# A change to a kernel

A Trainium2 kernel in raw Bass. Each change is traced through the code before it is run; then its result is given, and at the end why.

## The inputs

The reference program's inputs, by name, type and shape:

~~~text
x: float32 [128, 64, 128]
ctx_1024: float32 [128, 64, 128]
mask_BxS2_ff1: float32 [128, 64]
mask_BxS2_bk0: bool [128, 64]
g_xattn: float32 [4]
g_ffn: float32 [4]
L0_xattn_Wq: float32 [1024, 128]
L0_xattn_Wk: float32 [256, 128]
L0_xattn_Wv: float32 [256, 128]
L0_xattn_Wo: float32 [128, 1024]
L0_ffn_W_qkv: float32 [128, 384]
L0_ffn_b_qkv: float32 [384]
L0_ffn_W_gate: float32 [128, 8]
L0_ffn_b_gate: float32 [8]
L0_ffn_W_experts: float32 [8, 128, 128]
L0_ffn_b_experts: float32 [8, 128]
L1_xattn_Wq: float32 [128, 128]
L1_xattn_bq: float32 [128]
L1_xattn_Wk: float32 [128, 128]
L1_xattn_bk: float32 [128]
L1_xattn_Wv: float32 [128, 128]
L1_xattn_bv: float32 [128]
L1_xattn_Wo: float32 [128, 128]
L1_xattn_bo: float32 [128]
L1_ffn_sg: float32 [352, 128]
L1_ffn_su: float32 [352, 128]
L1_ffn_sd: float32 [128, 352]
L1_ffn_rg: float32 [7, 352, 128]
L1_ffn_ru: float32 [7, 352, 128]
L1_ffn_rd: float32 [7, 128, 352]
L1_ffn_wr: float32 [7, 128]
L1_ffn_rb: float32 [7]
L2_xattn_rms_scale: float32 [128]
L2_xattn_q_w: float32 [4, 128, 32]
L2_xattn_kv_w: float32 [2, 1, 128, 32]
L2_xattn_out_w: float32 [4, 32, 128]
L2_ffn_Wr: float32 [128, 8]
L2_ffn_br: float32 [8]
L2_ffn_W1: float32 [8, 128, 512]
L2_ffn_W2: float32 [8, 512, 128]
L3_xattn_Wq: float32 [128, 1024]
L3_xattn_Wk: float32 [128, 1024]
L3_xattn_Wv: float32 [128, 1024]
L3_xattn_Wo: float32 [1024, 128]
L3_ffn_W_r: float32 [128, 128]
L3_ffn_W_k: float32 [128, 128]
L3_ffn_W_v: float32 [128, 128]
L3_ffn_mu_r: float32 [128]
L3_ffn_mu_k: float32 [128]
~~~

## The kernel

This version passes the check below. Parts that the changes do not touch are left out, as marked.

~~~python
import itertools
from contextlib import ExitStack
import concourse.bass as bass
from concourse import mybir
ALU = mybir.AluOpType
ACT = mybir.ActivationFunctionType
F32 = mybir.dt.float32
F32R = mybir.dt.float32r
U8 = mybir.dt.uint8
U32 = mybir.dt.uint32
BF16 = mybir.dt.bfloat16
AX_X = mybir.AxisListType.X
P = 128
B, S, D = 128, 64, 128
NT = B * S // P
GT = 256
TPG = GT // P
BPG = GT // S
NG = B * S // GT
PAIRS = NG // 2
# ... lines 21 to 27 left out
E_FF0 = 8
# ... lines 29 to 43 left out
SMALL_AT, _n = {}, 0
for _name, _w in SMALL:
    SMALL_AT[_name] = (_n, _n + _w)
# ... lines 47 to 52 left out
    SMALL_AT[_name] = (LATE_AT + 1024 * _i, LATE_AT + 1024 * (_i + 1))
# ... lines 54 to 58 left out
CHUNK = 8
# ... lines 60 to 64 left out
ROWS = E_FF2 * REGION
XG = 2
# ... lines 67 to 72 stand in the diff
        self.n, self.name, self.order, self.uses = n, name, order, uses
        self.body_banks = body_banks
        self.heads, self.scale, self.cross = heads, scale, cross
        self.experts, self.top = experts, top
# ... lines 77 to 83 stand in the diff
        return (self.front if item in self.front else self.body).index(item)
def stages(text):
# ... lines 86 to 89 left out
        kind = name.rstrip("0123456789.")
# ... lines 91 to 93 left out
def make_layers():
    attention = {"T": 2, "A": 2}
    narrow = {"T": 2, "A": 1}
    l0x = Layer(0, "l0x", stages(
# ... lines 98 to 105 stand in the diff
    l1f = Layer(3, "l1f", [], {}, (0, 1, 2, 3), experts=E_FF1, top=2)
    l2x = Layer(4, "l2x", stages(
# ... lines 108 to 110 left out
    l3x = Layer(6, "l3x", stages(
        "T0- S0 T1- F+ P0 S1 Q2+ N0 Q0+ A0- K2+ P1 Q1+ A1- V2+ N1 K0+ W0- Q3+ K3+ L++ V0+ W1- M++ V3+ K1+ V1+"),
        attention, (6, 7), 16, 64 ** -0.5, True)
    l3f = Layer(7, "l3f", stages("KF L++ F+ M++ RF VF"), {}, (0, 1, 2))
    return [l0x, l0f, l1x, l1f, l2x, l2f, l3x, l3f]
class Group:
    def __init__(self, layer, pair, par):
        self.layer, self.pair, self.par = layer, pair, par
# ... lines 119 to 121 left out
    def back(self, n):
        return self.ahead(-n)
    def tile(self, t):
        return self.pair * (2 * TPG) + (self.par * TPG + t)
# ... lines 126 to 128 left out
        self.sem, self.per, self.base, n = sem, per, {}, self.credit
        for layer in layers:
# ... lines 131 to 133 left out
    def after(self, g, k):
        per = self.per[g.layer.name]
        return g.pair * (2 * per) + (self.base[g.layer.n] + g.par * per + k + 1)
# ... lines 137 to 140 left out
        for layer in layers:
# ... lines 142 to 150 left out
        self.slots, self.uses, self.base = slots, uses, base
        assert 2 * uses % len(slots) == 0
        self.total = NG * uses // len(slots)
    def bank(self, g, u):
        return self.slots[(g.par * self.uses + u) % len(self.slots)]
    def count(self, g, u):
        n = g.par * self.uses + u
        per_pair = 2 * self.uses // len(self.slots)
        return g.pair * per_pair + (self.base[self.slots[n % len(self.slots)]] + n // len(self.slots) + 1)
def build(nc, x_in, ctx_in, ctxT_in, mask1_in, mask2_in, small_in, late_in, w1_in, w2_in, out):
    layers = make_layers()
    L0X, L0F, L1X, L1F, L2X, L2F, L3X, L3F = layers
    base = {b: CREDIT for b in range(8)}
    bank_base = []
    for layer in layers:
        bank_base.append(dict(base))
        layer.front_ring = Ring((4, 5), len(layer.front), dict(base))
        layer.body_ring = Ring(layer.body_banks, len(layer.body), dict(base))
# ... lines 169 to 172 left out
        for ring in rings:
# ... lines 174 to 176 left out
    ctx = ExitStack()
    with ctx:
        def sb(name, shape, dt=F32):
            return ctx.enter_context(nc.sbuf_tensor(name, shape, dt))
        def step(name, **per):
            return Step(ctx.enter_context(nc.semaphore(name)), layers, per)
        def dma_step(name, **per):
            return DmaStep([ctx.enter_context(nc.semaphore(f"{name}{i}")) for i in range(2)], layers, per)
        ps = ctx.enter_context(nc.psum_tensor("ps", [P, 8, 512], F32))
        x_sb = sb("x_sb", [P, NT, D])
        small = sb("small", [P, SMALL_W])
        tgate = sb("tgate", [P, 8])
# ... lines 189 to 195 left out
        kT = sb("kT", [P, 2, GT])
        vsmall = sb("vsmall", [P, 2, BPG * 8 * 18])
        o_sb = sb("o_sb", [P, TPG, D])
        acc = sb("acc", [P, 2, TPG, D])
# ... lines 200 to 208 left out
        negmax = sb("negmax", [P, TPG, 16])
        den = sb("den", [P, TPG, 32])
        sm, rv = den[:, :, 0:16], den[:, :, 16:32]
        route = sb("route", [P, 8, TPG * 8])
        cmp_gt = sb("cmp_gt", [P, TPG, 8, 8])
# ... lines 214 to 220 stand in the diff
        with ExitStack() as shared:
            def sb_shared(name, shape):
                return shared.enter_context(nc.sbuf_tensor(name, shape, F32))
            arena_b = sb_shared("arena_b", [P, 8192])
            arena_a = sb_shared("arena_a", [P, 8192])
            probs = sb_shared("probs", [P, 2, TPG, 16 * S])
            pT = sb_shared("pT", [P, TPG, 8, P])
            oT = sb_shared("oT", [P, TPG, 8, P])
# ... lines 229 to 278 left out
        def w(name):
            a, b = SMALL_AT[name]
            return small[:, a:b]
        filled = [ctx.enter_context(nc.semaphore(f"filled{b}")) for b in range(8)]
        drained = [ctx.enter_context(nc.semaphore(f"drained{b}")) for b in range(8)]
        att = dict(l0x=2, l0f=2, l1x=2, l2x=2, l3x=2)
        all2 = dict(att, l3f=2)
        s_stats = step("s_stats", **dict(all2, l2x=4))
        s_aggr = step("s_aggr", **{k: 7 for k in all2})
        s_veps = step("s_veps", **dict({k: 1 for k in all2}, l2x=3))
# ... lines 289 to 295 stand in the diff
        s_mx = step("s_mx", **att)
        s_masked = step("s_masked", l1x=2, l2x=2)
# ... lines 298 to 311 stand in the diff
            return ctx.enter_context(nc.semaphore(name))
        m_iota, m_const, m_self = sem("m_iota"), sem("m_const"), sem("m_self")
# ... lines 314 to 335 left out
        s_small = ctx.enter_context(nc.semaphore("s_small"))
        s_bv = ctx.enter_context(nc.semaphore("s_bv"))
        s_ones = ctx.enter_context(nc.semaphore("s_ones"))
        s_swap = ctx.enter_context(nc.semaphore("s_swap"))
        s_rest = ctx.enter_context(nc.semaphore("s_rest"))
        s_x0 = ctx.enter_context(nc.semaphore("s_x0"))
        s_x = ctx.enter_context(nc.semaphore("s_x"))
        s_m1 = ctx.enter_context(nc.semaphore("s_m1"))
        s_m2 = ctx.enter_context(nc.semaphore("s_m2"))
        s_w1 = ctx.enter_context(nc.semaphore("s_w1"))
        s_hi = ctx.enter_context(nc.semaphore("s_hi"))
        s_lo = ctx.enter_context(nc.semaphore("s_lo"))
        s_late = ctx.enter_context(nc.semaphore("s_late"))
# ... lines 349 to 354 stand in the diff
        s_scale = ctx.enter_context(nc.semaphore("s_scale"))
        s_out = ctx.enter_context(nc.semaphore("s_out"))
        s_ready = ctx.enter_context(nc.semaphore("s_ready"))
        steps = [s_stats, s_aggr, s_veps, s_rstd, s_xn, s_rope, s_mx, s_masked, s_sub,
                 s_exp, s_sum, s_rv, s_probs, s_route, s_rexp, s_acc, s_mix, s_relu, s_upd, s_rank, s_res]
        ident = w("ident")
# ... lines 361 to 363 left out
        def v_heads(layer, par):
            nc2 = 2 if layer is L0X else 8
            arena = arena_a[:, par * 4096:par * 4096 + BPG * nc2 * S]
            return arena.rearrange("p (b c k) -> p b c k", b=BPG, k=S)
# ... lines 368 to 374 stand in the diff
            return vsmall[:, par, :].rearrange("p (b c e) -> p b c e", b=BPG, e=18)
        def v_rope(par):
# ... lines 377 to 407 left out
        def bank(b, n=512):
            return ps[:, b, 0:n]
# ... lines 410 to 413 left out
        def traverse(eng, do, start, top2, top1, unrolled=()):
            for layer in layers:
# ... lines 416 to 436 left out
                with eng.Fori(0, count) as pair:
                    at = Group(layer, pair, 0).ahead(first)
# ... lines 439 to 444 left out
        def _(sp):
# ... lines 446 to 462 left out
            sp.dma_start(small[:, FIRST_W:SMALL_W], small_in[:, FIRST_W:SMALL_W]).then_inc(s_rest, 16)
# ... lines 464 to 466 left out
            sp.dma_start(bv_col[:, :], small_in[0:1, a:b].rearrange("a n -> n a")).then_inc(s_bv, 16)
            def load_mask(dst, src, sem, n0, n1):
# ... lines 469 to 472 left out
            def start(layer):
                if layer is L0F:
                    sp.wait_ge(s_zero, 2)
# ... lines 476 to 481 stand in the diff
                    load_mask(masked, mask2_in, s_m2, 0, NT)
            def do(layer, item, g):
                if item == ("L", 0) and layer.cross:
                    if layer is L2X:
                        sp.wait_ge(s_xn.sem, s_xn.after(g.back(2), 3))
                        sp.dma_start(ctx_sb[:, g.par, :, :],
                                     ctx_v[:, bass.ds(g.tile(0), TPG), :]).then_inc(s_ctx.sem(g), 16)
                    else:
                        u = len(layer.front) - 1
                        back = g.back(2)
                        sp.wait_ge(drained[layer.front_ring.bank(back, u)], layer.front_ring.count(back, u))
# ... lines 493 to 500 stand in the diff
                    sp.wait_ge(s_upd.sem, s_upd.after(g, 0))
                    sp.dma_start(out_v[:, bass.ds(g.tile(0), TPG), :],
                                 x_sb[:, bass.ds(g.tile(0), TPG), :]).then_inc(s_out, 16)
            def load_tile(i):
                if i >= XG:
                    sp.wait_ge(m_tx, i - XG + 1)
                row = sp.value_load(table[0:1, 0, i:i + 1], min_val=0, max_val=ROWS - GT)
                sp.dma_start(xg[:, i % XG, :, :],
                             scr[bass.ds(row, GT), :].rearrange("(t p) d -> p t d", p=P)).then_inc(m_x[i % XG], 16)
# ... lines 510 to 518 left out
            def load_rows(i):
                if i >= XG1:
                    sp.wait_ge(n_tx, i - XG1 + 1)
                row = sp.value_load(table1[0][0:1, i:i + 1], min_val=0, max_val=ROWS1 - GT)
# ... lines 523 to 587 left out
        def _(pool):
# ... lines 589 to 599 left out
            pool.wait_ge(s_const, 3)
            def start(layer):
# ... lines 602 to 607 stand in the diff
                    pool.wait_ge(n_back, 1)
# ... lines 609 to 628 left out
            def gather_pair(n):
# ... lines 630 to 632 left out
                for k, t in itertools.product(range(2), range(TPG)):
                    at = k * NT + n * TPG + t
# ... lines 635 to 689 left out
            def do(layer, item, g):
                if item == ("L", 0):
# ... lines 692 to 694 left out
                    pool.wait_ge(s_xn.sem, s_xn.after(g.back(1), n - 1))
                    pool.tensor_tensor(rstd[:, 0:n], veps[:, 0:n], neghalf[:, 0:n],
                                       ALU.pow).then_inc(s_rstd.sem, 1)
                    if layer is L3X and g.tile(0) // TPG + 1 < NG:
# ... lines 699 to 708 stand in the diff
                    n = TPG * layer.experts
# ... lines 710 to 716 stand in the diff
                    pool.tensor_tensor(pr, pr, rv[:, t, 0:nh].unsqueeze(2).to_broadcast([P, nh, S]),
                                       ALU.mult).then_inc(s_probs.sem, 1)
            traverse(pool, do, start, top2, dispatch, unrolled=(L2X, L3X))
        @block.tensor
        def _(pe):
            def take(ring, g, u):
                b = ring.bank(g, u)
                pe.wait_ge(drained[b], ring.count(g, u) - 1)
                return b
            def wait_drained(ring, g, u):
                pe.wait_ge(drained[ring.bank(g, u)], ring.count(g, u))
            def last_uses(layer, kinds):
                return [v for v, item in enumerate(layer.front) if item[0] in kinds][-2:]
            def mm(o, lhsT, rhs, start=True, stop=True):
                return nc.tensor.matmul(o, lhsT, rhs, start=start, stop=stop, skip_group_check=True)
            def start(layer):
                if layer is L0X:
                    pe.wait_ge(s_small, 16)
                    pe.wait_ge(s_swap, 32)
# ... lines 736 to 741 stand in the diff
                    for b in range(8):
# ... lines 743 to 748 left out
            def front(layer, item, g):
# ... lines 750 to 791 left out
                elif kind == "V":
                    src = cT if layer.cross else xT
# ... lines 794 to 801 left out
                elif kind == "G":
                    ne = layer.experts
                    for t in range(TPG):
                        last = mm(o[:, t * ne:(t + 1) * ne], xT[:, t * P:(t + 1) * P], w(layer.name + "_wg"))
                elif kind == "C":
# ... lines 807 to 815 stand in the diff
                for j in range(2):
                    wait_drained(ring, g, ut + j)
                banks = [take(ring, g, u + j) for j in range(2)]
                pe.sem_inc(s_ready, 1)
                n = 2 if layer is L0X else 8
                for c, half, hb in itertools.product(range(n), range(2), range(2)):
                    rows = slice(half * S, (half + 1) * S)
                    to = slice((half ^ hb) * S, ((half ^ hb) + 1) * S)
                    w0, heads = 512 // n, 8 // n
                    last = mm(bank(banks[half])[to, c * w0:(c + 1) * w0],
                              v_heads(layer, g.par)[rows, 2 * t + hb, c, :],
# ... lines 827 to 836 stand in the diff
                    return
                u = layer.use(item) if kind != "S" else None
                xT = xcT[:, g.par, 0:GT]
                if kind == "S":
# ... lines 841 to 843 left out
                    if t == 0:
                        for v in last_uses(layer, ("Q", "K", "QK")):
# ... lines 846 to 852 stand in the diff
                        for half in range(2):
                            for hb in range(2):
# ... lines 855 to 859 left out
                    if layer is L2X:
                        pe.sem_inc(s_ready, 1)
# ... lines 862 to 866 left out
                    if layer in (L0X, L3X):
                        pe.sem_inc(s_ready, 1)
                        for c in range(8):
                            for half in range(2):
                                rows = slice(half * S, (half + 1) * S)
                                for hb in range(2):
                                    last = mm(o[hb * S:(hb + 1) * S, half * 512 + c * S:half * 512 + (c + 1) * S],
                                              qT[rows, g.par, c, t * P + hb * S:t * P + (hb + 1) * S],
                                              k_heads(g.par)[rows, c // 4 if layer is L0X else c, 2 * t + hb, :])
# ... lines 876 to 883 stand in the diff
                    for j in range(layer.uses["T"]):
                        b = take(ring, g, u + j)
                        for i in range(min(4, nchunk)):
                            c = 4 * j + i
# ... lines 888 to 893 stand in the diff
                    if t == 0:
                        for v in last_uses(layer, ("V",)):
                            wait_drained(fr, g, v)
# ... lines 897 to 899 left out
                    for j in range(layer.uses["A"]):
# ... lines 901 to 905 left out
                        if layer is L2X:
                            for c in range(2):
                                last = mm(o[:, c * 132:(c + 1) * 132], pT[:, t, c, :],
# ... lines 909 to 917 stand in the diff
                    wait_drained(ring, g, layer.use(("A", t)))
                    b = take(ring, g, u)
                    nc.tensor.transpose(bank(b)[:, 0:P], o_sb[:, t, :], ident).then_inc(filled[b], 1)
                elif kind == "W":
                    t = item[1]
                    chunks = 8 if layer in (L0X, L3X) else 1
                    if chunks == 8:
                        for v in range(layer.uses["A"]):
                            wait_drained(ring, g, layer.use(("A", t)) + v)
                    else:
                        wait_drained(ring, g, layer.use(("X", t)))
# ... lines 929 to 1121 left out
        def _(act):
            def wait_filled(ring, g, u):
                b = ring.bank(g, u)
                act.wait_ge(filled[b], ring.count(g, u))
                return b
            def wait_drained(ring, g, u):
                act.wait_ge(drained[ring.bank(g, u)], ring.count(g, u))
            def start(layer):
# ... lines 1130 to 1146 left out
                if layer is L0F:
                    act.wait_ge(s_zero, 2)
                    act.wait_ge(s_rest, 16)
                if layer in (L1F, L2F):
# ... lines 1151 to 1156 left out
                    for e in range(8):
                        nc.scalar.activation(as_r(up_hi(layer, e)), up_full(layer, e), ACT.Copy).then_inc(s_hi, 1)
# ... lines 1159 to 1165 stand in the diff
                    b = wait_filled(fr, g, u)
                    if layer is L2X:
                        nc.scalar.activation(xcT[:, g.par, :], bank(b), ACT.Identity,
                                             scale=rms_gain[:, 0:1]).then_inc(drained[b], 1)
                    else:
                        nc.scalar.activation(xcT[:, g.par, 0:GT], bank(b, GT), ACT.Copy).then_inc(drained[b], 1)
                elif kind == "Q" and layer is not L2X:
                    b = wait_filled(fr, g, u)
                    j = item[1]
                    nc.scalar.activation(qT[:, g.par, 2 * j:2 * j + 2, :].rearrange("p c t -> p (c t)"), bank(b),
                                         ACT.Copy).then_inc(drained[b], 1)
# ... lines 1177 to 1184 stand in the diff
                                         bias=w(layer.name + "_bk")).then_inc(drained[b], 1)
                elif kind == "V" and layer in (L0X, L3X):
                    b = wait_filled(fr, g, u)
# ... lines 1188 to 1193 stand in the diff
                    for half in range(2):
                        rows = slice(half * S, (half + 1) * S)
# ... lines 1196 to 1199 left out
                elif kind == "V" and layer is L2X:
                    b = wait_filled(fr, g, u)
                    for half in range(2):
                        rows = slice(half * S, (half + 1) * S)
                        last = nc.scalar.activation(v_rope(g.par)[rows, :, half * 32:(half + 1) * 32],
                                                    bank(b)[rows, 0:BPG * 32].rearrange("p (q d) -> p q d", d=32),
                                                    ACT.Copy)
# ... lines 1207 to 1223 stand in the diff
                    if layer in (L1X, L2X):
                        act.wait_ge(s_sub.sem, s_sub.after(g, t))
                    else:
                        wait_drained(layer.score_ring, g, t)
                    pr = probs[:, g.par, t, 0:layer.heads * S]
                    nc.scalar.activation(pr, pr, ACT.Exp, scale=layer.scale).then_inc(s_exp.sem, 1)
                elif kind == "T":
                    t = item[1]
                    for j in range(layer.uses["T"]):
                        b = wait_filled(ring, g, u + j)
                        n = min(4, layer.heads * S // P)
                        nc.scalar.activation(pT[:, t, 4 * j:4 * j + n, :].rearrange("p c t -> p (c t)"),
                                             bank(b, n * P), ACT.Copy).then_inc(drained[b], 1)
# ... lines 1237 to 1245 left out
                elif kind == "X":
                    t = item[1]
                    b = wait_filled(ring, g, u)
                    if layer is L1X:
                        nc.scalar.activation(oT[:, t, 0, :], bank(b, P), ACT.Identity,
                                             bias=bv_col[:, 0:1]).then_inc(drained[b], 1)
# ... lines 1252 to 1322 left out
        def _(dve):
            def wait_filled(ring, g, u):
                b = ring.bank(g, u)
                dve.wait_ge(filled[b], ring.count(g, u))
                return b
            def xt(g, t):
                return x_sb[:, bass.ds(g.tile(t), 1), :].rearrange("p a d -> p (a d)")
            def start(layer):
                if layer is not L0X:
                    dve.wait_ge(s_upd.sem, s_upd.base[layer.n])
# ... lines 1333 to 1339 left out
                if layer is L0F:
                    dve.memset(arena_a[:, 4096:8192], 0.0).then_inc(s_zero, 1)
# ... lines 1342 to 1347 stand in the diff
                        dve.memset(v18[:, :, :, 16 + half:17 + half], 1.0).then_inc(s_ones, 1)
                    dve.tensor_scalar(rms_gain[:, :], w("l2x_scale"), 1.0, None, ALU.add).then_inc(s_scale, 1)
# ... lines 1350 to 1446 left out
            def wait_drained(ring, g, u):
                dve.wait_ge(drained[ring.bank(g, u)], ring.count(g, u))
# ... lines 1449 to 1486 left out
            def softmax(layer, g, t):
                nh = layer.heads
# ... lines 1489 to 1495 left out
                back, ut = g.back(2), layer.use(("T", t))
# ... lines 1497 to 1508 left out
                elif layer is L0F:
# ... lines 1510 to 1512 left out
                    dve.tensor_scalar(negmax[:, t, :], m, -layer.scale, None, ALU.mult).then_inc(s_sub.sem, 1)
# ... lines 1514 to 1520 left out
            def softmax_sum(layer, g, t):
                nh = layer.heads
# ... lines 1523 to 1532 stand in the diff
                dve.reciprocal(rv[:, t, 0:nh], sm[:, t, 0:nh]).then_inc(s_rv.sem, 1)
            def residual(layer, g, t, src, extra=None):
                return dve.scalar_tensor_tensor(out=xt(g, t), in0=src, scalar=tgate[:, layer.n:layer.n + 1],
                                                in1=xt(g, t), op0=ALU.mult, op1=ALU.add)
# ... lines 1537 to 1543 stand in the diff
                    statistics(layer, g)
                elif kind == "M":
# ... lines 1546 to 1552 left out
                elif kind == "K" and layer is not L2X:
                    b = wait_filled(fr, g, u)
# ... lines 1555 to 1557 left out
                elif kind in ("Q", "K") and layer is L2X:
                    b = wait_filled(fr, g, u)
                    at = 0 if kind == "Q" else 2
# ... lines 1561 to 1567 left out
                    dve.tensor_tensor(c1, v(bank(b, GT)), cos, ALU.mult).then_inc(s_rope.sem, 1)
                    dve.tensor_tensor(c2, v(bank(b)[:, GT:2 * GT]), sin, ALU.mult).then_inc(s_rope.sem, 1)
# ... lines 1570 to 1605 stand in the diff
                    dve.wait_ge(s_rv.sem, s_rv.after(g, t))
                    for half in range(2):
                        rows = slice(half * S, (half + 1) * S)
                        last = dve.tensor_tensor(
                            o_sb[rows, t, :].rearrange("p (c a d) -> p c a d", a=2, d=e // 2),
                            src[rows, :, half, 0:e].rearrange("p c (a d) -> p c a d", a=2),
                            inv[rows, :, half, :].unsqueeze(3).to_broadcast([S, c, 2, e // 2]), ALU.mult)
# ... lines 1613 to 1641 stand in the diff
                    if layer is L1X:
                        dve.tensor_tensor(acc[:, g.par, t, :], bank(b, D), w("l1x_bo"), ALU.add).then_inc(drained[b], 1)
                        wait_drained(ring, g, u)
                        residual(layer, g, t, acc[:, g.par, t, :]).then_inc(s_upd.sem, 1)
                    else:
                        residual(layer, g, t, bank(b, D)).then_inc(drained[b], 1)
# ... lines 1648 to 1948 left out
    def rows(v, n=P):
# ... lines 1950 to 1999 left out
    half = ROPE_D // 2
# ... lines 2001 to 2037 left out
~~~

## The check

Each version is built for the chip and then run in the instruction-level simulator with its race detector on. The run must end, and the outputs must be finite and agree with the reference within bounds. A version can fail by a data race, a semaphore race, a deadlock, NaN or inf, wrong values, a read of memory that it has not written, or a refusal by the build. The simulator fills memory that was never written with NaN and refuses most reads of bytes that still belong to an earlier tile.

## Change 1, to the kernel above

~~~diff
--- before.py
+++ after.py
@@ -67,6 +67,7 @@
 XG1 = 4
 WG = 3
 UNIT0 = NG
+POOL_HEADS = {"l0f": range(1, 16, 3), "l1x": range(1, 16, 2)}
 class Layer:
     def __init__(self, n, name, order, uses, body_banks, heads=0, scale=1.0, cross=False,
                  experts=0, top=0):
@@ -77,7 +78,7 @@
         self.front = []
         self.body = []
         for item, lag in order:
-            if item[0] in ("L", "M", "H", "S", "P", "N"):
+            if item[0] in ("L", "M", "H", "S", "P", "N", "D"):
                 continue
             (self.front if lag == 1 else self.body).extend([item] * uses.get(item[0], 1))
     def use(self, item):
@@ -98,8 +99,8 @@
         "L++ T0- S0 T1- S1 P0 F+ A0- M++ Q0+ N0 K0+ A1- N1 Q1+ P1 Q2+ W0- Q3+ W1- V0+"),
         attention, (6, 7), 16, 64 ** -0.5, True)
     l0f = Layer(1, "l0f", stages(
-        "T1- S0 F+ T0- QK+ L++ G+ S1 A0- P0 H+ P1 E0.0+ E0.1+ A1- C+ V0+ N0 N1 Z0+ E1.0+ E1.1+ M++ Z1+"),
-        narrow, (6, 7), 16, 8 ** -0.5, False, E_FF0, 2)
+        "F+ S1 G+ QK+ D1 L++ H+ T0- E0.0+ T1- P0 E0.1+ A- V+ E1.0+ E1.1+ R- C+ P1 M++ Y+ S0+ D0+"),
+        {"T": 2}, (6, 7), 16, 8 ** -0.5, False, E_FF0, 2)
     l1x = Layer(2, "l1x", stages(
         "F+ QK+ S1 L++ T0- T1- P0 A0- A1- P1 M++ V+ S0+ X0- X1- W0- W1-"),
         narrow, (6, 7), 16, 8 ** -0.5, True)
@@ -214,7 +215,7 @@
         cmp_eq = sb("cmp_eq", [P, TPG, 8, 8])
         comb = sb("comb", [P, 2, TPG, 8])
         meta = sb("meta", [P, 2 * GT])
-        combT = meta[0:8, :].rearrange("p (a t) -> p a t", a=2)
+        combT = meta[0:9, :].rearrange("p (a t) -> p a t", a=2)
         rms_gain = sb("rms_gain", [P, 1])
         onemu = sb("onemu", [P, 2])
         bv_col = sb("bv_col", [P, 1])
@@ -289,7 +290,7 @@
         s_rstd = step("s_rstd", **{k: 1 for k in all2})
         s_xn = step("s_xn", **dict(all2, l2x=4))
         s_ctx = dma_step("s_ctx", l0x=16, l1x=16, l2x=16, l3x=16)
-        s_kspread = dma_step("s_kspread", l0f=256, l1x=128)
+        s_kspread = dma_step("s_kspread", l0f=16 * (16 - len(POOL_HEADS["l0f"])), l1x=16 * (16 - len(POOL_HEADS["l1x"])))
         p_ready = ctx.enter_context(nc.semaphore("p_ready"))
         k_pool = [ctx.enter_context(nc.semaphore(f"k_pool{i}")) for i in range(2)]
         s_rope = step("s_rope", l2x=4)
@@ -298,14 +299,14 @@
         s_sub = step("s_sub", l0f=2, l1x=2, l2x=2)
         s_exp = step("s_exp", l0x=2, l1x=2, l2x=2, l3x=2)
         s_sum = step("s_sum", l0x=2, l3x=2)
-        s_rv = step("s_rv", **att)
-        s_probs = step("s_probs", l0x=2, l0f=2, l3x=2)
+        s_rv = step("s_rv", l0x=2, l0f=1, l1x=2, l2x=2, l3x=2)
+        s_probs = step("s_probs", l0x=2, l3x=2)
         s_route = step("s_route", l0f=9)
         s_rexp = step("s_rexp", l0f=1)
-        s_acc = step("s_acc", l0f=12)
+        s_acc = step("s_acc", l0f=2)
         s_mix = step("s_mix", l3f=6)
         s_relu = step("s_relu", l3f=1)
-        s_upd = step("s_upd", l0f=2, l1x=2, l3f=1)
+        s_upd = step("s_upd", l1x=2, l3f=1)
         s_rank = step("s_rank", l0f=1)
         s_res = step("s_res", l2x=4, l3x=2)
         def sem(name):
@@ -349,6 +350,9 @@
         s_w2 = ctx.enter_context(nc.semaphore("s_w2"))
         s_const = ctx.enter_context(nc.semaphore("s_const"))
         s_zero = ctx.enter_context(nc.semaphore("s_zero"))
+        s_vzero = ctx.enter_context(nc.semaphore("s_vzero"))
+        s_vones = ctx.enter_context(nc.semaphore("s_vones"))
+        s_bvrow = ctx.enter_context(nc.semaphore("s_bvrow"))
         s_tanh = ctx.enter_context(nc.semaphore("s_tanh"))
         s_mask = ctx.enter_context(nc.semaphore("s_mask"))
         s_onemu = ctx.enter_context(nc.semaphore("s_onemu"))
@@ -368,7 +372,15 @@
         def k_spread(par):
             return arena_a[:, par * 4096:(par + 1) * 4096].rearrange("p (h t) -> p h t", h=16)
         def k_pool_after(g):
-            return g.pair * 128 + 128
+            n = 16 * len(POOL_HEADS[g.layer.name])
+            return g.pair * n + n + (PAIRS * 16 * len(POOL_HEADS["l0f"]) if g.layer is L1X else 0)
+        def k_pool_before(g):
+            return k_pool_after(g) - 16 * len(POOL_HEADS[g.layer.name])
+        v_flat = arena_b[:, 4096:4096 + 2 * 16 * 48].rearrange("p (a n w) -> p a n w", a=2, w=48)
+        head_ones = arena_b[:, 5632:5680]
+        scaled = oT[:, 0, :, :].rearrange("p (t e) d -> p t e d", t=2)
+        scaled2 = oT[:, 1, :, :].rearrange("p (t e) d -> p t e d", t=2)
+        turned_o = o_sb[:, :, :].rearrange("p t d -> p (t d)")
         def k_rope(par):
             return arena_b[:, par * GT:(par + 1) * GT].rearrange("p (b s) -> p b s", b=BPG)
         def v_small(par):
@@ -476,6 +488,13 @@
                     for b in L0X.body_banks:
                         sp.wait_ge(drained[b], bank_base[1][b])
                     load_mask(mask_staged(), mask1_in, s_m1, 0, NT)
+                    sp.wait_ge(s_rest, 16)
+                    a, b = SMALL_AT["l0f_bv"]
+                    row = w("l0f_be")[8:9, :].rearrange("p (c h d) -> p c h d", h=2, d=8)
+                    for half in range(2):
+                        sp.dma_start(row[:, :, half, :],
+                                     small_in[half * S:half * S + 1, a:b].rearrange("p (c d) -> p c d", d=8)
+                                     ).then_inc(s_bvrow, 16)
                 if layer is L1F:
                     for b in L1X.body_banks:
                         sp.wait_ge(drained[b], bank_base[3][b])
@@ -493,8 +512,10 @@
                         sp.dma_start(xcT[:, g.par, GT:2 * GT],
                                      ctxT_in[:, bass.ds(g.tile(0) * P, GT)]).then_inc(s_ctx.sem(g), 16)
                 if item == ("QK", 0):
-                    sp.wait_ge(drained[layer.front_ring.bank(g, 1)], layer.front_ring.count(g, 1))
-                    for h in range(16) if layer is L0F else range(0, 16, 2):
+                    sp.wait_ge(drained[layer.front_ring.bank(g, layer.use(item))], layer.front_ring.count(g, layer.use(item)))
+                    for h in range(16):
+                        if h in POOL_HEADS[layer.name]:
+                            continue
                         sp.dma_start(k_spread(g.par)[8 * h:8 * h + 8, h, :],
                                      kT[8 * h:8 * h + 8, g.par, :]).then_inc(s_kspread.sem(g), 16)
                 if item == ("VF", 0):
@@ -602,6 +623,7 @@
                 if layer is L0F:
                     for b in L0X.body_banks:
                         pool.wait_ge(drained[b], bank_base[1][b])
+                    pool.memset(arena_b[:, 4096:5680], 0.0).then_inc(s_vzero, 1)
                     pool.memset(arena_a[:, 0:4096], 0.0).then_inc(s_zero, 1)
                 if layer is L2X:
                     pool.wait_ge(n_out, UNIT0 + TILES1)
@@ -699,10 +721,10 @@
                         gather(g.tile(0) // TPG + 1)
                     if layer is L2X and g.tile(0) // TPG + 1 < NG:
                         gather_pair(g.tile(0) // TPG + 1)
-                if item == ("QK", 0) and layer is L1X:
-                    pool.wait_ge(drained[layer.front_ring.bank(g, 1)], layer.front_ring.count(g, 1))
+                if item == ("QK", 0) and layer in (L0F, L1X):
+                    pool.wait_ge(drained[layer.front_ring.bank(g, layer.use(item))], layer.front_ring.count(g, layer.use(item)))
                     pool.sem_inc(p_ready, 1)
-                    for h in range(1, 16, 2):
+                    for h in POOL_HEADS[layer.name]:
                         pool.dma_start(k_spread(g.par)[8 * h:8 * h + 8, h, :],
                                        kT[8 * h:8 * h + 8, g.par, :]).then_inc(k_pool[g.par], 16)
                 if item == ("G", 0):
@@ -710,7 +732,7 @@
                     pool.wait_ge(s_route.sem, s_route.after(g, 1))
                     pool.tensor_tensor(route[:, 1, 0:n], e_base[:, 0:n], route[:, 0, 0:n],
                                        ALU.pow).then_inc(s_rexp.sem, 1)
-                if item[0] == "N" and layer in (L0X, L0F, L3X):
+                if item[0] == "N" and layer in (L0X, L3X):
                     t, nh = item[1], layer.heads
                     pool.wait_ge(s_rv.sem, s_rv.after(g, t))
                     pr = probs[:, g.par, t, 0:nh * S].rearrange("p (h k) -> p h k", k=S)
@@ -736,6 +758,8 @@
                     pe.wait_ge(s_const, 3)
                 if layer is L0F:
                     pe.wait_ge(s_rest, 16)
+                    pe.wait_ge(s_bvrow, 32)
+                    pe.wait_ge(s_vones, 3)
                 if layer is L1F:
                     pe.wait_ge(s_w1, 16)
                 if layer is L2F:
@@ -807,9 +831,15 @@
                     pe.wait_ge(s_route.sem, s_route.after(g, 8))
                     for t in range(TPG):
                         last = nc.tensor.transpose(o[0:8, t * P:(t + 1) * P], comb[:, g.par, t, :], ident)
-                elif kind == "Z":
+                elif kind == "Y":
                     wait_drained(ring, g, layer.use(("C", 0)))
-                    last = mm(o[:, 0:D], combT[0:8, g.par, j * P:(j + 1) * P], w("l0f_be")[0:8, :])
+                    pe.wait_ge(s_acc.sem, s_acc.after(g, 1))
+                    for i in range(4):
+                        mm(o[:, 0:GT].rearrange("p (t d) -> p t d", d=D), ident, scaled[:, :, i, :],
+                           start=i == 0, stop=False)
+                    for t in range(TPG):
+                        last = mm(o[:, t * D:(t + 1) * D], combT[0:9, g.par, t * P:(t + 1) * P], w("l0f_be")[0:9, :],
+                                  start=False, stop=t == TPG - 1)
                 last.then_inc(filled[b], 1)
             def heads_times_values(layer, g, t, u, ut):
                 ring = layer.body_ring
@@ -827,10 +857,30 @@
                               pT[rows, t, c * heads:(c + 1) * heads, hb * S:(hb + 1) * S])
                     if (c, hb) == (n - 1, 1):
                         last.then_inc(filled[banks[half]], 1)
+            def heads_turned(layer, g, u):
+                ring, fr = layer.body_ring, layer.front_ring
+                wait_drained(fr, g, layer.use(("V", 0)))
+                for t, v in itertools.product(range(TPG), range(layer.uses["T"])):
+                    wait_drained(ring, g, layer.use(("T", t)) + v)
+                b = take(ring, g, u)
+                pe.sem_inc(s_ready, 1)
+                for t, hb, a, j in itertools.product(range(TPG), range(2), range(2), range(4)):
+                    rows = slice(32 * j, 32 * (j + 1))
+                    at = t * P + hb * S
+                    probabilities = pT[:, t, 2 * j + a, hb * S:(hb + 1) * S]
+                    mm(bank(b)[rows, at:at + S], v_flat[:, g.par, 4 * (2 * t + hb) + j, 16 * a:16 * a + 32],
+                       probabilities, start=a == 0, stop=a == 1)
+                for t, hb, a, j in itertools.product(range(TPG), range(2), range(2), range(4)):
+                    rows = slice(32 * j, 32 * (j + 1))
+                    at = t * P + hb * S
+                    probabilities = pT[:, t, 2 * j + a, hb * S:(hb + 1) * S]
+                    last = mm(bank(b)[rows, GT + at:GT + at + S], head_ones[:, 16 * a:16 * a + 32],
+                              probabilities, start=a == 0, stop=a == 1)
+                last.then_inc(filled[b], 1)
             def do(layer, item, g):
                 ring, fr = layer.body_ring, layer.front_ring
                 kind = item[0]
-                if kind in ("L", "M", "H", "P", "N"):
+                if kind in ("L", "M", "H", "P", "N", "D"):
                     return
                 if item in layer.front:
                     front(layer, item, g)
@@ -846,7 +896,6 @@
                             wait_drained(fr, g, v)
                         if layer in (L0F, L1X):
                             pe.wait_ge(s_kspread.sem(g), s_kspread.all(g))
-                        if layer is L1X:
                             pe.wait_ge(k_pool[g.par], k_pool_after(g))
                     if layer in (L0F, L1X):
                         pe.sem_inc(s_ready, 1)
@@ -876,8 +925,10 @@
                     last.then_inc(filled[b], 1)
                 elif kind == "T":
                     t = item[1]
-                    if layer in (L0X, L0F, L3X):
+                    if layer in (L0X, L3X):
                         pe.wait_ge(s_probs.sem, s_probs.after(g, t))
+                    elif layer is L0F:
+                        wait_drained(layer.score_ring, g, t)
                     else:
                         pe.wait_ge(s_exp.sem, s_exp.after(g, t))
                     nchunk = layer.heads * S // P
@@ -888,6 +939,14 @@
                             last = nc.tensor.transpose(bank(b)[:, i * P:(i + 1) * P],
                                                        probs[:, g.par, t, c * P:(c + 1) * P], ident)
                         last.then_inc(filled[b], 1)
+                elif kind == "A" and layer is L0F:
+                    heads_turned(layer, g, u)
+                elif kind == "R":
+                    wait_drained(ring, g, layer.use(("A", 0)))
+                    b = take(ring, g, u)
+                    for t in range(TPG):
+                        last = nc.tensor.transpose(bank(b)[:, t * P:(t + 1) * P], turned_o[:, t * P:(t + 1) * P], ident)
+                    last.then_inc(filled[b], 1)
                 elif kind == "A":
                     t = item[1]
                     ut = layer.use(("T", t))
@@ -909,9 +968,8 @@
                                           v_rope(g.par)[:, 2 * t:2 * t + 2, :])
                         else:
                             for c in range(8):
-                                e = 16 if layer is L0F else 18
-                                last = mm(o[:, c * 2 * e:(c + 1) * 2 * e], pT[:, t, c, :],
-                                          v_small(g.par)[:, 2 * t:2 * t + 2, c, 0:e])
+                                last = mm(o[:, c * 36:(c + 1) * 36], pT[:, t, c, :],
+                                          v_small(g.par)[:, 2 * t:2 * t + 2, c, :])
                         last.then_inc(filled[b], 1)
                 elif kind == "X":
                     t = item[1]
@@ -1159,7 +1217,7 @@
             def do(layer, item, g):
                 ring, fr = layer.body_ring, layer.front_ring
                 kind = item[0]
-                if kind in ("L", "M", "H", "N", "S"):
+                if kind in ("L", "M", "H", "N", "S", "D"):
                     return
                 u = layer.use(item) if kind != "P" else None
                 if kind == "F":
@@ -1177,8 +1235,8 @@
                 elif kind == "QK":
                     b = wait_filled(fr, g, u)
                     act.wait_ge(s_kspread.sem(g.back(2)), s_kspread.all(g.back(2)))
-                    if layer is L1X and not (type(g.pair) is int and g.pair == 0):
-                        act.wait_ge(k_pool[g.par], k_pool_after(g) - 128)
+                    if layer is L1X or not (type(g.pair) is int and g.pair == 0):
+                        act.wait_ge(k_pool[g.par], k_pool_before(g))
                     nc.scalar.activation(qT[:, g.par, 0, :], bank(b, GT), ACT.Identity,
                                          bias=w(layer.name + "_bq"))
                     nc.scalar.activation(kT[:, g.par, :], bank(b)[:, GT:2 * GT], ACT.Identity,
@@ -1188,6 +1246,15 @@
                     j = item[1]
                     o = arena_a[:, g.par * 4096 + j * 512:g.par * 4096 + (j + 1) * 512]
                     last = nc.scalar.activation(o, bank(b), ACT.Copy)
+                    last.then_inc(drained[b], 1)
+                elif kind == "V" and layer is L0F:
+                    b = wait_filled(fr, g, u)
+                    for half in range(2):
+                        rows = slice(half * S, (half + 1) * S)
+                        to = v_flat[rows, g.par, :, :].rearrange("p n (k e) -> p n k e", e=16)
+                        last = nc.scalar.activation(to[:, :, 0:3:2, 8 * half:8 * half + 8],
+                                                    bank(b)[rows, 0:BPG * 64].rearrange("p (n a d) -> p n a d", a=2, d=8),
+                                                    ACT.Copy)
                     last.then_inc(drained[b], 1)
                 elif kind == "V" and layer is L1X:
                     b = wait_filled(fr, g, u)
@@ -1207,17 +1274,15 @@
                     last.then_inc(drained[b], 1)
                 elif kind == "C":
                     b = wait_filled(fr, g, u)
-                    nc.scalar.activation(combT[:, g.par, :], bank(b, GT)[0:8, :], ACT.Copy).then_inc(drained[b], 1)
+                    nc.scalar.activation(combT[0:8, g.par, :], bank(b, GT)[0:8, :], ACT.Copy).then_inc(drained[b], 1)
                 elif kind == "P" and layer is L0F:
                     t = item[1]
                     act.wait_ge(s_sub.sem, s_sub.after(g, t))
-                    act.wait_ge(s_rv.sem, s_rv.after(g.back(1), t))
                     b = layer.score_ring.bank(g, t)
                     for h in range(layer.heads):
                         last = nc.scalar.activation(probs[:, g.par, t, h * S:(h + 1) * S],
                                                     score_bank(b)[:, h * S:(h + 1) * S], ACT.Exp,
-                                                    bias=negmax[:, t, h:h + 1], scale=layer.scale,
-                                                    accum_out=sm[:, t, h:h + 1])
+                                                    bias=negmax[:, t, h:h + 1], scale=layer.scale)
                     last.then_inc(drained[b], 1)
                 elif kind == "P":
                     t = item[1]
@@ -1342,6 +1407,12 @@
                 if layer is L0F:
                     dve.wait_ge(s_zero, 2)
                     dve.wait_ge(s_rest, 16)
+                    dve.memset(meta[0:9, :], 1.0).then_inc(s_vones, 1)
+                    dve.wait_ge(s_vzero, 1)
+                    for half in range(2):
+                        rows = slice(half * S, (half + 1) * S)
+                        ones_of = head_ones[rows, :].rearrange("p (k e) -> p k e", e=16)
+                        dve.memset(ones_of[:, 0:3:2, 8 * half:8 * half + 8], 1.0).then_inc(s_vones, 1)
                     for half in range(2):
                         rows = slice(half * S, (half + 1) * S)
                         v18 = vsmall[rows, :, :].rearrange("p a (n e) -> p a n e", e=18)
@@ -1523,10 +1594,6 @@
                 pr = probs[:, g.par, t, 0:nh * S].rearrange("p (h k) -> p h k", k=S)
                 if layer in (L1X, L2X):
                     return
-                if layer is L0F:
-                    wait_drained(layer.score_ring, g, t)
-                    dve.reciprocal(rv[:, t, 0:nh], sm[:, t, 0:nh]).then_inc(s_rv.sem, 1)
-                    return
                 dve.wait_ge(s_exp.sem, s_exp.after(g, t))
                 dve.tensor_reduce(sm[:, t, 0:nh], pr, AX_X, ALU.add).then_inc(s_sum.sem, 1)
                 dve.wait_ge(s_sum.sem, s_sum.after(g, t))
@@ -1537,7 +1604,7 @@
             def do(layer, item, g):
                 ring, fr = layer.body_ring, layer.front_ring
                 kind = item[0]
-                u = layer.use(item) if kind not in ("L", "M", "H", "S", "P", "N") else None
+                u = layer.use(item) if kind not in ("L", "M", "H", "S", "P", "N", "D") else None
                 if kind == "L":
                     if layer is L0X and type(g.pair) is int and (g.pair, g.par) == (1, 0):
                         dve.wait_ge(s_x, 16)
@@ -1570,36 +1637,30 @@
                     dve.wait_ge(s_rope.sem, s_rope.after(g, n + 1))
                     turned = v(qT[:, g.par, 0, :]) if kind == "Q" else k_rope(g.par)
                     dve.tensor_tensor(turned, c1, c2, ALU.add).then_inc(drained[b], 1)
-                elif kind == "V" and layer is L0F:
-                    b = wait_filled(fr, g, u)
-                    for half in range(2):
-                        rows = slice(half * S, (half + 1) * S)
-                        bv = w(layer.name + "_bv")[rows, :].rearrange("p (c d) -> p c d", d=8)
-                        last = dve.tensor_tensor(v_small(g.par)[rows, :, :, half * 8:(half + 1) * 8],
-                                                 bank(b)[rows, 0:BPG * 64].rearrange("p (q c d) -> p q c d", c=8, d=8),
-                                                 bv.unsqueeze(1).to_broadcast([S, BPG, 8, 8]), ALU.add)
-                    last.then_inc(drained[b], 1)
                 elif kind == "G":
                     routing(layer, g, wait_filled(fr, g, u))
-                elif kind == "S":
+                elif kind == "D" or kind == "S" and layer is not L0F:
                     softmax(layer, g, item[1])
-                elif kind == "A" and layer in (L0F, L1X, L2X):
+                elif kind == "A" and layer is L0F:
+                    b = wait_filled(ring, g, u)
+                    inverse = acc[:, 0, :, :].rearrange("p t d -> p (t d)")
+                    dve.reciprocal(inverse, bank(b)[:, GT:2 * GT]).then_inc(s_rv.sem, 1)
+                    dve.wait_ge(s_rv.sem, s_rv.after(g, 0))
+                    dve.tensor_tensor(turned_o, bank(b, GT), inverse, ALU.mult).then_inc(drained[b], 1)
+                elif kind in ("R", "Y"):
+                    own = ring if kind == "R" else fr
+                    b = wait_filled(own, g, u)
+                    if kind == "R":
+                        wait_drained(fr, g, layer.use(("Y", 0)))
+                    xs = x_sb[:, bass.ds(g.tile(0), TPG), :]
+                    dve.scalar_tensor_tensor(out=xs, in0=bank(b, GT).rearrange("p (t d) -> p t d", d=D),
+                                             scalar=tgate[:, layer.n:layer.n + 1], in1=xs,
+                                             op0=ALU.mult, op1=ALU.add).then_inc(drained[b], 1)
+                elif kind == "A" and layer in (L1X, L2X):
                     t = item[1]
                     b = wait_filled(ring, g, u)
                     e = 16 if layer is not L2X else 64
                     c = 8 if layer is not L2X else 2
-                    if layer is L0F:
-                        src = bank(b, c * 2 * e).rearrange("p (c b e) -> p c b e", b=2, e=e)
-                        wait_drained(fr, g, layer.use(("Z", t)))
-                        for half in range(2):
-                            rows = slice(half * S, (half + 1) * S)
-                            last = dve.tensor_tensor(o_sb[rows, t, :].rearrange("p (c e) -> p c e", e=e),
-                                                     src[rows, :, half, :],
-                                                     acc[rows, g.par, t, :].rearrange("p (c e) -> p c e", e=e), ALU.add)
-                        last.then_inc(drained[b], 1)
-                        wait_drained(ring, g, u)
-                        residual(layer, g, t, o_sb[:, t, :]).then_inc(s_upd.sem, 1)
-                        return
                     src = bank(b, c * 2 * (e + 2)).rearrange("p (c b e) -> p c b e", b=2, e=e + 2)
                     inv = den[:, t, 0:c * 4].rearrange("p (c b a) -> p c b a", b=2, a=2)
                     dve.reciprocal(inv, src[:, :, :, e:e + 2]).then_inc(s_rv.sem, 1)
@@ -1613,29 +1674,15 @@
                     last.then_inc(drained[b], 1)
                 elif kind == "E":
                     t, j = item[1:]
-                    if j == 0:
-                        dve.wait_ge(s_upd.sem, s_upd.after(g.back(2), t))
-                    a = acc[:, g.par, t, :]
                     b = wait_filled(fr, g, u)
-                    for i in range(4):
-                        e = 4 * j + i
-                        src, cw = bank(b)[:, i * D:(i + 1) * D], comb[:, g.par, t, e:e + 1]
-                        if e == 0:
-                            add = dve.tensor_scalar(a, src, cw, None, ALU.mult)
-                        else:
-                            add = dve.scalar_tensor_tensor(out=a, in0=src, scalar=cw, in1=a,
-                                                           op0=ALU.mult, op1=ALU.add)
-                        if i < 3:
-                            add.then_inc(s_acc.sem, 1)
-                            dve.wait_ge(s_acc.sem, s_acc.after(g, 6 * t + 3 * j + i))
-                        else:
-                            add.then_inc(drained[b], 1)
-                            wait_drained(fr, g, u)
-                elif kind == "Z":
-                    t = item[1]
-                    b = wait_filled(fr, g, u)
-                    a = acc[:, g.par, t, :]
-                    dve.tensor_tensor(a, bank(b, D), a, ALU.add).then_inc(drained[b], 1)
+                    share = comb[:, g.par, t, 4 * j:4 * j + 4].unsqueeze(2).to_broadcast([P, 4, D])
+                    dve.tensor_tensor((scaled, scaled2)[j][:, t, :, :], bank(b).rearrange("p (e d) -> p e d", d=D), share,
+                                      ALU.mult).then_inc(drained[b], 1)
+                    if j == 1:
+                        wait_drained(fr, g, layer.use(("E", t, 0)))
+                        wait_drained(fr, g, u)
+                        dve.tensor_tensor(scaled[:, t, :, :], scaled[:, t, :, :], scaled2[:, t, :, :],
+                                          ALU.add).then_inc(s_acc.sem, 1)
                 elif kind == "W":
                     t = item[1]
                     b = wait_filled(ring, g, u)
~~~

### Trace

1. Hunks in order.
- `POOL_HEADS`; "D" joins the ringless kinds.
- l0f stage string and uses: banks 4, 5 (front), 6, 7 (body).
- `combT` grows to `meta[0:9]`.
- Counts of `s_kspread`, `s_rv`, `s_probs`, `s_acc`, `s_upd` change; new `s_vzero`, `s_vones`, `s_bvrow`.
- `k_pool_after/before`, `v_flat`, `head_ones` (arena_b 4096:5680), `scaled`, `scaled2` (oT), `turned_o` (o_sb).
- SP: bias row into `l0f_be` row 8; K copies skip the Pool heads. Pool: memset, K copies in l0f, no N in l0f.
- PE: Y, `heads_turned`, R, new T wait. ACT: V for l0f, C rows 0:8, P without `accum_out`. DVE: memsets, A, R, Y, E; the old V, Z and sum work is removed.

2. Rings. Front: F0 G1 QK2 E0.0=3 E0.1=4 V5 E1.0=6 E1.1=7 C8 Y9, ten uses; even indices use bank 4, odd bank 5. Body: T0 T0 T1 T1 A R, six uses; A is on bank 6, R on bank 7. Both satisfy `2 * uses % len(slots) == 0`. QK moved from index 1 to 2, and SP and Pool now use `layer.use(item)`: 2 in l0f, 1 in l1x.

3. K copies. NG = 8192/256 = 32, PAIRS = 16. l0f Pool heads are 1,4,7,10,13: 80 per group; SP has 11 heads: 176. l1x splits 8/8, 128 each. `k_pool[par]` in l0f reaches 80, 160, ..., 1280. In l1x pair 0, after = 128+1280 = 1408 and before = 1280; the last pair reaches 1280+2048 = 3328. ACT skips its wait only for l0f pair 0, where nothing preceded. Could group g+2's increments satisfy g's wait? Pool issues g+2 only after ACT's QK(g+2), which waited for the full earlier count, so no.

4. K overwrite. At iteration i PE runs S1(i), then QK(i+1). The copies for i+1 overwrite the spread read by S0/S1(i-1), both earlier on PE, whose matmuls complete in program order; QK's fill, ACT's drain and then the copy follow. S0(i+1) waits on QK's drain and both DMA counts; S1(i+1) follows it on PE.

5. Deadlock walk at iteration i.
PE: F(i+1) S1(i) G QK(i+1) T0(i-1) E0.0 T1(i-1) E0.1 A(i-1) V E1.0 E1.1 R(i-1) C Y S0(i+1).
DVE: G D1(i) L(i+2) H E0.0 E0.1 A(i-1) E1.0 E1.1 R(i-1) M(i+2) Y D0(i+1).
ACT: F QK T0 T1 P0(i) V C P1(i).
E0.0 needs G's drain; H precedes it on DVE and needs Pool's G, which precedes Pool's QK and L. V needs E0.0 drained. E1.1 needs V drained, behind P0(i), whose D0(i) closed the previous iteration. Y needs C drained and two adds. S0(i+1) needs P0(i) drained. R on DVE waits for Y(i-1), finished earlier. No cycle in these edges.

6. Softmax. With the `s_rv` and DVE drain waits gone, can D0(i+1) overwrite `negmax` under P0(i)? D0 needs the scores of S0(i+1), and PE takes that score slot only after P0(i)'s drain (the score ring's slot lines are left out). `sm` is no longer written in l0f. T waits `wait_drained(layer.score_ring, g, t)`, carried by the last exp on the in-order ACT queue. Probabilities are unnormalised there, which step 7 must repair.

7. `heads_turned`. V copies PSUM column 16n+8a+d to `v_flat` column 32a+8half+d. The stationary slice 16a:16a+32 puts head pair c=2j+a in output row 32j+16a+8half+d = 16c+8half+d. For a=0 columns 16:32 are zero; for a=1 the first 16 are zero. The other head's rows see zeros as well. Index 4*(2t+hb)+j runs 0..15. Columns t*128+hb*64 fill 0:256, sums fill 256:512: exactly one bank. `head_ones` has the same pattern, so each row receives its own head's denominator. Every exp row contains its maximum, so the sum is at least near 1.

8. Written bits there. Order t,hb,a,j: four starts go to quadrants 0..3, then four accumulations at the same columns. The Trainium skill's PSUM page says a start clears bits, not data, over the bank and written quadrants. The next start comes after both halves of the previous group, so no open sum is lost. Output partitions 0/32/64/96 are the column positions allowed; contraction is 128 throughout, so row tiles do not differ.

9. First writes. Pool clears arena_b 4096:5680 (1536+48 columns) after L0X's body banks drain. DVE waits `s_vzero`, writes both halves of the ones; with the meta memset `s_vones` reaches 3, and PE start waits 3. ACT's first V follows a PE fill behind that wait. Does the staged mask share those columns? The body of `mask_staged` is left out; the printed lines show no overlap.

10. `v_flat[par]` reuse: ACT's V(i+1) overwrites what PE's A(i-1) reads; A precedes V on PE and ACT waits for V's fill. `pT` for T0(i) is filled after A(i-1) on PE. Both close.

11. DVE A: reciprocal into `acc[:,0]`, own wait on `s_rv.after(g, 0)` with count 1, then a product with one PSUM input. `o_sb` reuse: R(i-2) was filled and waited on by DVE before A(i-1). R transposes to tokens by features, after A's drain.

12. Bias row. Two copies of 64 floats go into `(c h d)` of row 8 after `s_rest` 16; PE waits 32, the full count. `combT[8]` is 1.0, ACT writes only 0:8, and C follows PE's `s_vones` wait. Thus V's missing bias arrives through Y, because the weights sum to one; R and Y use the same `tgate`. Column order 16c+8half+d agrees with step 7.

13. Experts. `scaled` and `scaled2` are [P,2,4,128] views. The add waits both drains and signals `s_acc` twice; Y waits index 1. PE sums four slices by `ident`, start only at i=0, then adds two K=9 products into columns with bits set. Row tiles of K=128 and K=9 meet in one bank; both use row group 0, so they cannot overlap on separate rows. DVE's E0.0(i+1) overwrites `scaled` after a fill that follows Y(i) on PE. oT's former L0X readers are earlier on PE.

14. Residuals. Y(g) updates x at iteration g-1 and R(g) at g+1; `wait_drained(fr, g, layer.use(("Y", 0)))` orders them. `s_upd` loses l0f, so the l1x start wait is weaker. R(0)'s drain of bank 7 was needed by T0(1)'s second PE fill, and DVE's later fills follow it. For R(31) the l1x body fills wait on the same bank before the late statistics. Lines 1333 to 1339 are left out.

15. Removed calls. `softmax_sum` loses its l0f branch, and `s_exp` has no l0f entry. The string has no N; if DVE calls it from N, nothing calls it for l0f. The dispatch line is left out, so this stays a residual risk.

16. Weighing. No certain fault emerged. The riskiest new access is PE's read of `v_flat` and `head_ones` in arena_b, closed by `pe.wait_ge(s_vones, 3)` and the drain wait for V. Remaining doubt is in unseen arena users and waits. The forecast is a pass.

Verdict before the run: it passes the check (chance of passing: 77 in 100).

### Result

The version passed the check. It also gave the right result on a Trainium2 chip.

## Why change 1 passed

A near version read memory that it had not written, or went out of bounds:

~~~text
RuntimeError: Attempt to read data for sbuf tensor kT (id: 16) accessed memory that's uninitialized
~~~

From that version to this one:

~~~diff
--- before.py
+++ after.py
@@ -513,5 +513,5 @@
                                      ctxT_in[:, bass.ds(g.tile(0) * P, GT)]).then_inc(s_ctx.sem(g), 16)
                 if item == ("QK", 0):
-                    sp.wait_ge(drained[layer.front_ring.bank(g, 1)], layer.front_ring.count(g, 1))
+                    sp.wait_ge(drained[layer.front_ring.bank(g, layer.use(item))], layer.front_ring.count(g, layer.use(item)))
                     for h in range(16):
                         if h in POOL_HEADS[layer.name]:
@@ -723,5 +723,5 @@
                         gather_pair(g.tile(0) // TPG + 1)
                 if item == ("QK", 0) and layer in (L0F, L1X):
-                    pool.wait_ge(drained[layer.front_ring.bank(g, 1)], layer.front_ring.count(g, 1))
+                    pool.wait_ge(drained[layer.front_ring.bank(g, layer.use(item))], layer.front_ring.count(g, layer.use(item)))
                     pool.sem_inc(p_ready, 1)
                     for h in POOL_HEADS[layer.name]:
@@ -834,10 +834,11 @@
                 elif kind == "Y":
                     wait_drained(ring, g, layer.use(("C", 0)))
-                    for t in range(TPG):
-                        mm(o[:, t * D:(t + 1) * D], combT[0:9, g.par, t * P:(t + 1) * P], w("l0f_be")[0:9, :], stop=False)
                     pe.wait_ge(s_acc.sem, s_acc.after(g, 1))
                     for i in range(4):
-                        last = mm(o[:, 0:GT].rearrange("p (t d) -> p t d", d=D), ident, scaled[:, :, i, :],
-                                  start=False, stop=i == 3)
+                        mm(o[:, 0:GT].rearrange("p (t d) -> p t d", d=D), ident, scaled[:, :, i, :],
+                           start=i == 0, stop=False)
+                    for t in range(TPG):
+                        last = mm(o[:, t * D:(t + 1) * D], combT[0:9, g.par, t * P:(t + 1) * P], w("l0f_be")[0:9, :],
+                                  start=False, stop=t == TPG - 1)
                 last.then_inc(filled[b], 1)
             def heads_times_values(layer, g, t, u, ut):
~~~

In l0f the new order places front uses as F 0, G 1, QK 2. K copies may start only after ACT has written `kT`, and ACT signals that by draining QK's bank. Both SP and Pool now wait on `layer.front_ring.bank(g, layer.use(item))` with the count of the same use: index 2, bank 4 in l0f, and index 1 in l1x.

The near version waited on the literal use 1. Before the change that was QK in both layers. In the new l0f order it is G on bank 5, which DVE takes in `routing` (its body is left out) and whose matmuls PE issues before QK's, so its drain says nothing of an ACT write of `kT`. SP or Pool could then copy `kT[8 * h:8 * h + 8, g.par, :]` before the activation had filled it. The message names `kT` as uninitialized, which fits the first l0f groups; the reading queue, SP or Pool, is not named. The rule comes from the code: a drain count vouches for the use it indexes and the earlier uses of that bank, not for a later use. The uninitialized-read report comes from the message. PE's later waits on the copy semaphores prove that a copy ended, not that its source was ready.

The same diff also reorders Y, which does not touch `kT` and is not what the message reports. In the near version both bias matmuls kept the default `start=True`. By the Trainium skill's PSUM page the second start clears the bank's written bits in the quadrants written, so the first `ident` matmul would have overwritten tile 0's bias product. The passing order starts only at i=0, as step 13 says.

The trace in hindsight. The forecast was right. Step 2 decided it: QK moved from index 1 to 2 and both copy queues follow it by `layer.use(item)`; it did not spell out that index 1 is now G's drain. Recounts agree: 80 and 176 increments per l0f group, 1408 and 3328 in l1x, 1584 columns in 4096:5680, `s_vones` 3. Steps 6, 9, 14 and 15 rest partly on left-out lines: score slots, `mask_staged`, the start waits and the N dispatch. The pass settles these for the simulator, and the chip run gave the right result; it does not show those lines. Step 16 ranked `v_flat` and `head_ones` as riskiest, while the near run shows the `kT` source wait was as exposed.

To carry over. When a stage order is rewritten, recompute every ring index held as a literal on other queues, and check that the awaited drain belongs to the engine use that writes the bytes a DMA then reads.
